# A change to a kernel

A Trainium2 kernel in raw Bass. Each change is traced through the code before it is run; then its result is given, and at the end why.

## The inputs

From the reference program:

~~~python
kernel_name = 'mk_macaron_d2_jaxref_r8_c91a48'
~~~

The reference program's inputs, by name, type and shape:

~~~text
L0_attn_x: float32 [2, 1024, 256]
L0_attn_w_qkv: float32 [6144, 256]
L0_attn_w_out: float32 [256, 2048]
L0_ffn_w_gate_up: float32 [2048, 256]
L0_ffn_w_proj: float32 [256, 1024]
L1_attn_W_Q: float32 [256, 256]
L1_attn_W_K: float32 [256, 256]
L1_attn_W_V: float32 [256, 256]
L1_ffn_gate_w: float32 [8, 256]
L1_ffn_gate_b: float32 [8]
L1_ffn_W1: float32 [8, 128, 256]
L1_ffn_W2: float32 [8, 256, 128]
L1_ffn_W3: float32 [8, 128, 256]
L1_ffn_Ws1: float32 [128, 256]
L1_ffn_Ws2: float32 [256, 128]
L1_ffn_Ws3: float32 [128, 256]
~~~

## The kernel

This version passes the check below. Parts that the changes do not touch are left out, as marked.

~~~python
import math
from collections import namedtuple
import numpy as np
import concourse.bass as bass
from concourse import mybir
from concourse.alu_op_type import AluOpType as ALU
B, S, D = 2, 1024, 256
P = 128
TT = S // P
DC = D // P
HALF = 512
NHALF = S // HALF
TPH = HALF // P
HEADS, HD = 16, 128
PAIRS = HEADS // 2
FF = 4 * D
FT = FF // P
# ... lines 18 to 23 left out
RMS_EPS = float(np.finfo(np.float32).eps)
SM_SCALE = 1.0 / math.sqrt(HD)
def shape_tables():
# ... lines 27 to 33 left out
    half = D // 2
# ... lines 35 to 39 left out
    down = (f(1.0) / scale).astype(f)
# ... lines 41 to 49 left out
class Signal:
    def __init__(self, sem, stages, per_pair, per_head, first):
        self.sem, self.stages, self.per_pair, self.per_head, self.first = sem, stages, per_pair, per_head, first
# ... lines 53 to 59 left out
    def before(self, b, stage):
        return sum(B * count for count, _ in self.stages[:stage]) + b * self.stages[stage][0]
    def in_pair(self, p, i):
        return self.first + p * self.per_pair + i
    def in_head(self, n, i):
        return n * self.per_head + i
def build_program(nc, x, w_qkv, w_out, w_gu, w_proj, W_Q, W_K, W_V, gate_w, gate_b, W1, W2, W3, Ws1, Ws2, Ws3,
                  t_rope, t_xpos, t_decay, t_small, t_ident, t_ones, out):
    f32, f32r, bf16, fp16 = mybir.dt.float32, mybir.dt.float32r, mybir.dt.bfloat16, mybir.dt.float16
# ... lines 69 to 72 left out
    place = {"at": base}
    size_of = {f32: 4, f32r: 4, bf16: 2, fp16: 2}
    def sb(name, shape, dt):
        n = size_of[dt]
        for s in shape[1:]:
            n *= s
        t = nc.alloc_sbuf_tensor_at(name, list(shape), dt, offset=place["at"])
        place["at"] += -(-n // 32) * 32
        return t
# ... lines 82 to 127 left out
    ones = small[:, 0:1]
# ... lines 129 to 149 left out
    q_thr = sb("q_thr", [P, NG], f32)
    top_setup = place["at"]
# ... lines 152 to 157 stand in the diff
    sq_sum = sb("sq_sum", [P, NHALF, 2, HALF], f32)
    ms4 = sb("ms4", [P, TT], f32)
    inv05 = sb("inv05", [P, TT], f32)
    top_ffn = place["at"]
    place["at"] = phase0
    lgT = sb("lgT", [NE, S], f32)
# ... lines 164 to 195 left out
    top_ret = place["at"]
    place["at"] = wffn_at
    at_lo = sb("at_lo", [P, TT, HALF], f32r)
    assert place["at"] <= wffn_at + 16384
    place["at"] = top_setup
    w_all = [sb("w_all0", [P, HEADS, D], f32)]
    place["at"] = max(place["at"], top_moe)
# ... lines 203 to 217 stand in the diff
    oT_hi = sb("oT_hi", [P, 2, D], f32r)
    oT_lo = sb("oT_lo", [P, 2, D], f32r)
# ... lines 220 to 225 stand in the diff
    nbias = sb("nbias", [P, 16], f32)
    rsum = sb("rsum", [P, 16], f32)
# ... lines 228 to 230 left out
    rope = sb("rope", [P, 2, S], f32)
    top_att = place["at"]
# ... lines 233 to 240 left out
    X_STAGES = [(TT, TT), (HEADS * TT, 2 * TT), (TT, TT), (NX * TT, NX * TT), (TT, TT), (NX * TT, NX * TT)]
    LN_X = [FFN_X[0], ATT_X, FFN_X[1], MOE_X[0], RET_X, MOE_X[1]]
    NLN = len(LN_X)
    def x_final(b, l, t):
        if l in (4, NLN):
            return x_added.before(0, l - 1) + TPH * down_no[NX - 1, NHALF * b + t // TPH] + t % TPH + 1
        return x_added.at(b, LN_X[l] - TT + t + 1)
    PHASES = [(b, half) for b in range(B) for half in range(NHALF)]
    NS = len(PHASES) * FT
    AFTER_UP = {2: 0, 3: 1, 5: 2, 7: 3}
# ... lines 251 to 257 stand in the diff
    BLOCKS = SLOTS // 4
    PV_LAG = 7
    P_EXP = 15
    QKO = [2, 3, 0, 1]
    PRE_QKO = [2, 0, 3, 1]
    QK_READY = {0: 3, 4: 4, 8: 7, 12: 8}
    W_ORDER = [1, 0, 2]
    Side = namedtuple("Side", "name d i bank after")
# ... lines 266 to 283 left out
    SIDES = {}
    SIDES["even"] = {**always,
        11: [Side("wo", 0, 0, 7, op7)],
        12: [Side("qk", 1, 3, 6, ("qk", 1, 2)), Side("op", 0, 0, 7, ("wo", 0, 0))]}
    SIDES["odd"] = {**always,
        1: [Side("w", 1, 1, 7, op2)],
        2: [Side("qk", 0, 6, 6, ("qk", 0, 5)), Side(*op3, 7, ("w", 1, 1))],
        7: [Side("w", 1, 0, 7, op5)],
        8: [Side("qk", 1, 1, 6, ("qk", 1, 0)), Side(*op6, 7, ("w", 1, 0))],
# ... lines 293 to 300 stand in the diff
        5: [Side("ln", 1, 1, 7, ("ln", 1, 0))],
        6: [Side("ln", 1, 2, 6, ("qk", 0, 7))],
        7: [Side("v", 0, 2, 7, ("ln", 1, 1))],
        8: [Side("qk", 1, 0, 6, ("ln", 1, 2)), Side("v", 0, 3, 7, ("v", 0, 2))],
        9: [Side("ln", 1, 3, 7, ("v", 0, 3))],
        10: [Side("qk", 1, 1, 6, ("qk", 1, 0)), Side("v", 1, 0, 7, ("ln", 1, 3))],
# ... lines 307 to 339 left out
    with ctx:
        def signal(name, per_b=0, per_pair=0, stages=1, per_head=0, first=0):
            parts = [(per_b // stages, per_b // stages)] * stages if isinstance(per_b, int) else per_b
            return Signal(ctx.enter_context(nc.semaphore(name)), parts, per_pair, per_head, first)
        two_banks = [ctx.enter_context(nc.psum_tensor(f"banks{i}", [P, 2 * HALF], f32)) for i in range(4)]
        bank = [two_banks[i // 2][:, (i % 2) * HALF:(i % 2 + 1) * HALF] for i in range(8)]
# ... lines 346 to 354 left out
        x_added = signal("x_added", X_STAGES, SLOTS, first=B * TT)
# ... lines 356 to 366 left out
        sq_psum, ms_ready, inv_ready = (signal(n, per_head=len(PHASES)) for n in ("sq_psum", "ms_ready", "inv_ready"))
# ... lines 368 to 391 left out
        w_psum, w_hi_done, w_lo_done = (signal(n, per_head=3) for n in ("w_psum", "w_hi_done", "w_lo_done"))
        wo_psum, wo_hi_done, wo_lo_done = (signal(n, per_head=1) for n in ("wo_psum", "wo_hi_done", "wo_lo_done"))
        rope_shift = signal("rope_shift", 0, 2 * 8)
        qk_psum, rope_cos_done, rope_b, rope_sum, qk_hi, qk_lo = (
            signal(n, 0, 8) for n in ("qk_psum", "rope_cos_done", "rope_b", "rope_sum", "qk_hi", "qk_lo"))
        v_psum, v_hi_done, v_lo_done = (signal(n, 0, 4) for n in ("v_psum", "v_hi_done", "v_lo_done"))
# ... lines 398 to 542 left out
        def _(pool):
            def rsqrt_ln(b, l, half):
                pool.wait_ge(ln_var.sem, ln_var.at(b, NHALF * l + half + 1))
                tiles = slice(half * TPH, (half + 1) * TPH)
                nc.gpsimd.tensor_tensor(rstd[:, b, tiles], ve[:, b, tiles], neg_half[:, tiles], ALU.pow).then_inc(ln_rstd.sem, 1)
# ... lines 548 to 550 left out
            def ffn(f, l):
                def lo(s):
                    pool.wait_ge(h_hi_done.sem, h_hi_done.in_head(f, s + 1))
                    at = (slice(None), s // FT % NHALF, s % FT, slice(None))
                    nc.gpsimd.tensor_tensor(hT_lo[at], ff_h[:, s % 3, :], fl(hT_hi[at]), ALU.subtract).then_inc(h_lo_pool.sem, 1)
                def sum_squares(s):
# ... lines 557 to 563 left out
                    nc.gpsimd.tensor_tensor(sq_sum[:, phase % NHALF, ht % 2, :], sq_sum[:, phase % NHALF, (ht - 1) % 2, :], ff_sq[:, s % 2, :],
                                            ALU.add).then_inc(sq_added.sem, 1)
                def rsqrt_rms(phase):
                    pool.wait_ge(ms_ready.sem, ms_ready.in_head(f, phase + 1))
                    tiles = slice(phase % NHALF * TPH, (phase % NHALF + 1) * TPH)
                    nc.gpsimd.tensor_tensor(inv05[:, tiles], ms4[:, tiles], neg_half[:, tiles], ALU.pow).then_inc(inv_ready.sem, 1)
# ... lines 570 to 593 left out
            def rope_lo(j, c):
                r, k = j // 4, QKO[j % 4]
                cols = slice(k % 2 * HALF, (k % 2 + 1) * HALF)
                pool.wait_ge(qk_hi.sem, c(qk_hi, j + 1))
                nc.gpsimd.tensor_tensor(QK_lo[:, r, k // 2, cols], rp_q[:, j % 2, :], QK_hi[:, r, k // 2, cols],
                                        ALU.subtract).then_inc(qk_lo.sem, 1)
            def attention_pair(body, base):
# ... lines 601 to 604 left out
                def probs_lo(z, d):
                    k = ((base + d) * SLOTS + z) % 3
                    pool.wait_ge(ph_done.sem, of(ph_done, z + 1, d))
                    nc.gpsimd.tensor_tensor(Pl[:, z % 4, :], Pm[:, k, :], Ph[:, z % 4, :], ALU.subtract).then_inc(pl_done.sem, 1)
                def sides_of(s):
                    if s >= 0:
                        return [side for side in SIDES[body][s] if side.name == "qk"]
                    if has_before(body):
                        return [side._replace(d=side.d - 1) for side in SIDES[body_of(base - 1)][s + SLOTS] if side.name == "qk"]
                    return []
                for s in range(SLOTS if has_slots(body) else 1):
                    if has_slots(body):
                        for side in sides_of(s - 1):
                            c = (lambda sig, i, d=side.d: of(sig, i, d))
                            pool.wait_ge(rope_sum.sem, c(rope_sum, side.i - 1))
                            rope_sine(side.i, c)
                    if s:
                        probs_lo(s - 1, 0)
# ... lines 623 to 631 stand in the diff
            def attention():
                pool.wait_ge(rope_in.sem, 16)
                def pre(sig, i):
                    return sig.in_pair(0, i)
                for j in range(4):
                    if j >= 2:
                        pool.wait_ge(rope_sum.sem, pre(rope_sum, j - 1))
                    rope_sine(j, pre, PRE_QKO)
                for half in range(NHALF):
                    rsqrt_ln(1, 1, half)
                attention_pair("first", 0)
                attention_pair("second", 1)
                for p in range(2, NP - 1):
                    attention_pair("odd" if p % B else "even", p)
                attention_pair("last", NP - 1)
                attention_pair("tail", NP)
            def experts(m, l):
                rsqrt_ln(1, l, 0)
                rsqrt_ln(1, l, 1)
                for i, (e, c) in enumerate(UPS):
                    slot = (m * NX + e) % LAG
                    pool.wait_ge(mo_hi_done.sem, mo_hi_done.in_head(m, i + 1))
                    nc.gpsimd.tensor_tensor(mT_lo[:, slot, c, :], mo_h[:, i % 2, :], mT_hi[:, slot, c, :],
                                            ALU.subtract).then_inc(mo_lo_done.sem, 1)
# ... lines 656 to 658 left out
            def rotation(b, groups):
                for g in groups:
# ... lines 661 to 663 left out
                    nc.gpsimd.tensor_tensor(rot[:, g % 2, 0, :], rot[:, g % 2, 0, :], rot[:, g % 2, 1, :], ALU.subtract).then_inc(r_even.sem, 1)
                    for n, (which, chunk) in enumerate(((2, 1), (0, 0))):
                        pool.wait_ge(r_qhi.sem, r_qhi.at(b, 2 * g + n + 1))
                        nc.gpsimd.tensor_tensor(rq_lo[:, m, chunk, cols], rot[:, g % 2, which, :], fl(rq_hi[:, m, chunk, cols]),
                                                ALU.subtract).then_inc(r_qlo.sem, 1)
            def retention(b, l):
# ... lines 670 to 673 left out
                for i, (nh, mt, c0) in enumerate(RET_STEPS):
                    pool.wait_ge(r_athi.sem, r_athi.at(b, i + 1))
                    nc.gpsimd.tensor_tensor(at_lo[:, mt, c0:], ra_[:, i % 4, c0:], fl(at_hi[:, mt, c0:]),
                                            ALU.subtract).then_inc(r_atlo.sem, 1)
# ... lines 678 to 688 left out
        def _(act):
# ... lines 690 to 722 left out
            def ffn(f, l):
# ... lines 724 to 728 left out
                def hi(s):
                    act.wait_ge(h_ready.sem, h_ready.in_head(f, s + 1))
                    nc.scalar.activation(hT_hi[:, s // FT % NHALF, s % FT, :], ff_h[:, s % 3, :], copy).then_inc(h_hi_done.sem, 1)
                def square(s):
                    phase, ht = s // FT, s % FT
                    if ht > 2:
                        act.wait_ge(sq_added.sem, sq_added.in_head(f, phase * (FT - 1) + ht - 2))
                    elif ht and phase:
                        act.wait_ge(sq_added.sem, sq_added.in_head(f, phase * (FT - 1)))
                    to = ff_sq[:, s % 2, :] if ht else sq_sum[:, phase % NHALF, 0, :]
                    nc.scalar.activation(to, ff_h[:, s % 3, :], ACT.Square).then_inc(h_sq_done.sem, 1)
                for s in range(NS):
                    phase, ht = s // FT, s % FT
                    silu(s)
                    if s:
                        hi(s - 1)
                        square(s - 1)
                    if phase == 0 and ht == 3:
                        ln_hi(0, l, 1)
                    if phase in (1, 2) and ht == 6:
# ... lines 749 to 760 stand in the diff
                act.wait_ge(w_psum.sem, ready)
                act.wait_ge(w_scales.sem, N_SCALES)
                nc.scalar.activation(aT_hi[:, m].rearrange("p c o -> p (c o)"), src, copy,
                                     scale=w_inv[:, m:m + 1]).then_inc(w_hi_done.sem, 1)
            def values_hi(k, i, src, ready):
                act.wait_ge(v_psum.sem, ready)
                nc.scalar.activation(V_hi[:, k, 2 * i:2 * i + 2, :].rearrange("p t o -> p (t o)"), src, copy).then_inc(v_hi_done.sem, 1)
# ... lines 768 to 771 left out
            def rope_hi(j, summed, order=QKO):
                r, k = j // 4, order[j % 4]
                act.wait_ge(rope_sum.sem, summed)
                nc.scalar.activation(QK_hi[:, r, k // 2, k % 2 * HALF:(k % 2 + 1) * HALF], rp_q[:, j % 2, :],
                                     copy).then_inc(qk_hi.sem, 1)
            def attention_pair(body, base):
# ... lines 778 to 834 left out
                for s in range(SLOTS if has_slots(body) else TAIL):
# ... lines 836 to 841 left out
                    if has_slots(body):
                        if s == 0 and body == "first":
                            rope_hi(3, of(rope_sum, 4))
                        for side in sides_of(s - 2):
                            rope_hi(side.i, of(rope_sum, side.i + 1, side.d))
# ... lines 847 to 849 left out
            def attention():
                def pre(sig, i):
# ... lines 852 to 866 stand in the diff
                    attention_pair("odd" if p % B else "even", p)
                attention_pair("last", NP - 1)
                attention_pair("tail", NP)
# ... lines 870 to 915 left out
            def retention_weights_hi(part):
                act.wait_ge(ret_in.sem, 16 * 3)
                if part == 2:
                    nc.scalar.activation(r_hi[:, part], r_raw[:, part], copy, scale=l_inv[:, 2:3]).then_inc(r_hi_done.sem, 1)
# ... lines 920 to 964 left out
        def _(dve):
# ... lines 966 to 970 left out
            def ln_variance(b, l, half):
                step = [(NHALF * l + half) * N_LN_STEPS]
                tiles = slice(half * TPH, (half + 1) * TPH)
# ... lines 974 to 990 left out
            def ln_normalise(b, l, half, tiles=range(TPH)):
                dve.wait_ge(ln_rstd.sem, ln_rstd.at(b, NHALF * l + half + 1))
                for t in (half * TPH + j for j in tiles):
                    nc.vector.tensor_scalar(XN[:, t, :], X[:, b, t, :], mean[:, b, t:t + 1], rstd[:, b, t:t + 1],
                                            ALU.subtract, ALU.mult).then_inc(xn_ready.sem, 1)
# ... lines 996 to 1001 left out
            def part(i, n, q):
# ... lines 1003 to 1064 left out
            def gate_weights_split():
                nc.vector.tensor_scalar(gwT_hi[:], gwT[:], w_inv[:, 3:4], None, ALU.mult).then_inc(gw_split.sem, 1)
                dve.wait_ge(gw_split.sem, 1)
                nc.vector.scalar_tensor_tensor(gwT_lo[:], gwT[:], w_inv[:, 3:4], gwT_hi[:], ALU.mult, ALU.subtract).then_inc(gw_split.sem, 1)
            def late_norm_sums():
                dve.wait_ge(l_squared.sem, N_SQUARES)
                nc.vector.tensor_reduce(l_sum[:, 0:2], l_sq[:], AX, ALU.add).then_inc(l_step.sem, 1)
                nc.vector.tensor_tensor(l_sum[:, 2:3], l_sq_r[:, 0:1], l_sq_r[:, 1:2], ALU.add).then_inc(l_step.sem, 1)
# ... lines 1073 to 1094 left out
            def expert_weights_lo(q):
                dve.wait_ge(mo_whi.sem, 2 * q + 1)
                nc.vector.scalar_tensor_tensor(w13_lo[q % LAG][:].rearrange("p a c i -> p (a c i)"), bank[6], l_inv[:, 0:1],
                                               w13_hi[q % LAG][:].rearrange("p a c i -> p (a c i)"), ALU.mult,
                                               ALU.subtract).then_inc(mo_wlo.sem, 1)
                dve.wait_ge(mo_whi.sem, 2 * q + 2)
                nc.vector.scalar_tensor_tensor(w2_lo[q % LAG][:], bank[7][:, 0:D], l_inv[:, 1:2], w2_hi[q % LAG][:],
                                               ALU.mult, ALU.subtract).then_inc(mo_wlo.sem, 1)
            def ffn(f, l):
# ... lines 1104 to 1113 left out
                def lo(s):
                    dve.wait_ge(h_hi_done.sem, h_hi_done.in_head(f, s + 1))
                    at = (slice(None), s // FT % NHALF, s % FT, slice(None))
                    nc.vector.tensor_tensor(hT_lo[at], ff_h[:, s % 3, :], fl(hT_hi[at]), ALU.subtract).then_inc(h_lo_done.sem, 1)
# ... lines 1118 to 1124 stand in the diff
                    src = bank[END_BANKS[f][j] if phase == len(PHASES) - 1 else 4 + j % 2]
                    dve.wait_ge(inv_ready.sem, inv_ready.in_head(f, phase + 1))
                    dve.wait_ge(down_ready.sem, down_ready.in_head(f, phase * TPH + j + 1))
                    nc.vector.scalar_tensor_tensor(X[:, b, t, :], src[:, 0:D], inv05[:, t:t + 1], X[:, b, t, :],
                                                   ALU.mult, ALU.add).then_inc(x_added.sem, 1)
                    ln_statistics(b, l + 1, t)
                ln_variance(0, l, 1)
                for s in range(NS):
# ... lines 1133 to 1175 left out
                    if f == 1 and phase == 1:
                        if ht == 1:
                            late_norm_maximum()
                        if ht == 4:
# ... lines 1180 to 1196 stand in the diff
                nc.vector.scalar_tensor_tensor(aT_lo[:, m].rearrange("p c o -> p (c o)"), src, w_inv[:, m:m + 1],
                                               aT_hi[:, m].rearrange("p c o -> p (c o)"), ALU.mult,
                                               ALU.subtract).then_inc(w_lo_done.sem, 1)
            def values_lo(k, i, src, ready):
                dve.wait_ge(v_hi_done.sem, ready)
                to, of = (x[:, k, 2 * i:2 * i + 2, :].rearrange("p t o -> p (t o)") for x in (V_lo, V_hi))
                nc.vector.tensor_tensor(to, src, of, ALU.subtract).then_inc(v_lo_done.sem, 1)
            def rope_cos(j, src, shifted, order=QKO):
                half = order[j % 4] % 2
                dve.wait_ge(rope_shift.sem, shifted)
                nc.vector.tensor_tensor(src, src, rope[:, 0, half * HALF:(half + 1) * HALF], ALU.mult).then_inc(rope_cos_done.sem, 1)
            def rope_add(j, src, c):
# ... lines 1209 to 1214 stand in the diff
                def of_head(sig, i, d=0):
                    return sig.in_head((base + d) // B, i)
                def maximum(z):
# ... lines 1218 to 1220 left out
                    nc.vector.tensor_scalar(nbias[:, z:z + 1], nmax[:, z:z + 1], s_scale[:], P_EXP * math.log(2.0),
                                            ALU.mult, ALU.add).then_inc(bias_done.sem, 1)
# ... lines 1223 to 1225 left out
                def out_lo(w, d):
                    dve.wait_ge(o_hi_done.sem, of(o_hi_done, w + 1, d))
                    nc.vector.tensor_tensor(O_lo[:], bank[4 + w % 2], fl(O_hi[:]), ALU.subtract).then_inc(o_lo_done.sem, 1)
                def second_part(side):
                    src = bank[side.bank]
                    if side.name == "qk":
                        rope_cos(side.i, src, of(rope_shift, 2 * (side.i + 1), side.d))
                        dve.wait_ge(qk_lo.sem, of(qk_lo, side.i - 1, side.d))
# ... lines 1234 to 1241 left out
                    elif side.name == "wo":
                        dve.wait_ge(wo_hi_done.sem, of_head(wo_hi_done, 1))
                        nc.vector.scalar_tensor_tensor(oT_lo[:].rearrange("p r d -> p (r d)"), src, w_back[:, 2:3],
                                                       fl(oT_hi[:].rearrange("p r d -> p (r d)")), ALU.mult,
                                                       ALU.subtract).then_inc(wo_lo_done.sem, 1)
                def add_head(side):
                    dve.wait_ge(op_psum.sem, of(op_psum, side.i + 1, side.d))
                    dve.wait_ge(rinv_done.sem, of(rinv_done, side.i // 2 + 1, side.d))
                    for j in range(2):
# ... lines 1251 to 1253 left out
                        nc.vector.scalar_tensor_tensor(X[:, of_x, t, :], bank[side.bank][:, j * D:(j + 1) * D], rinv[:, q:q + 1],
                                                       X[:, of_x, t, :], ALU.mult, ALU.add).then_inc(x_added.sem, 1)
                        if body in ("last", "tail") and side.d < 0 and q >= TT:
                            ln_statistics(of_x, 2, t)
# ... lines 1258 to 1263 stand in the diff
                        second_part(side if s else side._replace(d=side.d - 1))
                    if body != "tail" and block_done(s, body):
# ... lines 1266 to 1269 left out
                        if s > 1 and has_slots(body):
                            sum_inverse(s // 4 - 1, 0)
# ... lines 1272 to 1309 stand in the diff
                    attention_pair("odd" if p % B else "even", p)
                attention_pair("last", NP - 1)
                attention_pair("tail", NP)
# ... lines 1313 to 1359 left out
            def experts(m, l):
# ... lines 1361 to 1367 left out
                def add(n):
                    e, c = DOWNS[n]
                    b, half = c // NHALF, c % NHALF
                    for i in range(2):
                        dve.wait_ge(mo_down.sem, mo_down.in_head(m, 2 * n + i + 1))
                        src = bank[down_bank[n] + i]
                        for j in range(2):
                            t = half * TPH + 2 * i + j
                            weight = dw05[:, b, t, e:e + 1] if e < NE else mo_back05[:]
                            nc.vector.scalar_tensor_tensor(X[:, b, t, :], src[:, j * D:(j + 1) * D], weight, X[:, b, t, :],
                                                           ALU.mult, ALU.add).then_inc(x_added.sem, 1)
                            if m == 0 and e == NX - 1:
                                ln_statistics(b, l + 1, t)
# ... lines 1381 to 1417 left out
            def retention_weights_lo(part):
# ... lines 1419 to 1425 left out
                for odd in range(2):
                    cols = slice(odd * P, (odd + 1) * P)
                    dve.wait_ge(r_hi_done.sem, 2 * part + odd + 1)
                    nc.vector.scalar_tensor_tensor(r_lo[:, part, :, cols], raw[:, :, :, odd], l_inv[:, 2:3], r_hi[:, part, :, cols],
                                                   ALU.mult, ALU.subtract).then_inc(r_lo_done.sem, 1)
            def rotation(b, groups):
                for g in groups:
# ... lines 1433 to 1451 left out
                    nc.vector.tensor_tensor(to[:, 2, :], odd, to[:, 2, :], ALU.add).then_inc(r_odd.sem, 1)
            def retention(b, l):
                def v_lo(t):
                    dve.wait_ge(r_vhi.sem, r_vhi.at(b, t + 1))
                    nc.vector.tensor_tensor(rv_lo[:, t, :], bank[4 + t % 4][:, 0:D], fl(rv_hi[:, t, :]), ALU.subtract).then_inc(r_vlo.sem, 1)
# ... lines 1457 to 1466 left out
                def add(t):
                    dve.wait_ge(r_out.sem, r_out.at(b, t + 1))
                    nc.vector.scalar_tensor_tensor(X[:, b, t, :], bank[MIX_BANK[b][t]][:, 0:D], l_back[:, 2:3], X[:, b, t, :],
                                                   ALU.mult, ALU.add).then_inc(x_added.sem, 1)
                    ln_statistics(b, l + 1, t)
# ... lines 1472 to 1492 left out
                for t in range(TPH, TT):
                    add(t)
                    if t >= TPH + 2 and b == B - 1:
# ... lines 1496 to 1503 stand in the diff
            for b in range(B):
# ... lines 1505 to 1507 left out
        def _(pe):
            nc.disable_value_cache = False
            def split3(to, hi, lo, rhs_hi, rhs_lo, first, last):
# ... lines 1511 to 1529 left out
            for i, (c, r0) in enumerate(SETUP_GU):
# ... lines 1531 to 1533 left out
                pe.wait_ge(quant_step[r0 // FT].sem, N_QUANT)
# ... lines 1535 to 1549 left out
            def x_ready(b, l, half):
                pe.wait_ge(xT_done.sem, xT_done.at(b, l * LN_GROUPS + DC * (half + 1)))
            def ffn(f, l):
# ... lines 1553 to 1555 left out
                else:
                    pe.wait_ge(exp_done.sem, exp_done.in_pair(NP - 1, SLOTS))
# ... lines 1558 to 1571 left out
                def squares(phase):
                    pe.wait_ge(sq_added.sem, sq_added.in_head(f, (phase + 1) * (FT - 1)))
# ... lines 1574 to 1580 stand in the diff
                    n, half, rows = phase * TPH + j, phase % NHALF, slice(j * P, (j + 1) * P)
# ... lines 1582 to 1592 stand in the diff
                            s = phase * FT + ht
                            if ht in POOL_LO:
# ... lines 1595 to 1598 left out
                        last = nc.tensor.matmul(to[:, 0:D], hT_lo[:, half, ht, rows], WpT[:, ht, :], start=False, stop=ht == FT - 1)
                    last.then_inc(down_ready.sem, 1)
                for s in range(NS):
                    phase, ht = s // FT, s % FT
                    up(s)
                    if phase == 0 and ht == 2:
                        if f:
                            pe.wait_ge(x_added.sem, x_added.before(0, l))
# ... lines 1607 to 1622 left out
                    if phase and ht == SQUARES_AFTER:
                        squares(phase - 1)
                    if phase and ht in AFTER_UP:
                        down(phase - 1, AFTER_UP[ht])
                if f == 0:
                    for i in range(3):
# ... lines 1629 to 1644 stand in the diff
                    for r in range(2):
                        last = nc.tensor.transpose(to[:, (c * 2 + r) * P:(c * 2 + r + 1) * P],
                                                   a_raw[:, m, r, c * P:(c + 1) * P], ident[:])
                last.then_inc(w_psum.sem, 1)
            def project(b, j, to, order=QKO):
                r, m, half = j // 4, order[j % 4] // 2, order[j % 4] % 2
                head = slice(r * HD, (r + 1) * HD)
                for c in range(DC):
                    last = split3(to, aT_hi[:, m, c, head], aT_lo[:, m, c, head], x16[:, b, c, half, 0, :], x16[:, b, c, half, 1, :],
                                  c == 0, c == DC - 1)
                last.then_inc(qk_psum.sem, 1)
            def values(b, i, to):
                for t in (2 * i, 2 * i + 1):
                    half, rows = t // TPH, slice(t % TPH * P, (t % TPH + 1) * P)
                    for c in range(DC):
                        last = split3(to[:, t % 2 * 2 * HD:(t % 2 + 1) * 2 * HD], x16[:, b, c, half, 0, rows], x16[:, b, c, half, 1, rows],
                                      aT_hi[:, 2, c, :], aT_lo[:, 2, c, :], c == 0, c == DC - 1)
                last.then_inc(v_psum.sem, 1)
            def attention_pair(body, base):
# ... lines 1664 to 1667 left out
                def scores_of(z):
                    r, q = z // TT, slice(z % TT * P, (z % TT + 1) * P)
                    if z in QK_READY:
                        pe.wait_ge(qk_lo.sem, of(qk_lo, QK_READY[z]))
# ... lines 1672 to 1682 left out
                def times_v(part, d):
# ... lines 1684 to 1692 left out
                    if w == 0:
                        pe.wait_ge(v_lo_done.sem, of(v_lo_done, quarter + 1, d))
                    for kt in (2 * quarter, 2 * quarter + 1):
                        done = split3(bank[4 + w % 2], V_hi[:, (base + d) % 2, kt, hw], V_lo[:, (base + d) % 2, kt, hw], PT_hi[:, w % 2, kt, :], PT_lo[:, w % 2, kt, :],
                                      kt == 0, kt == TT - 1)
# ... lines 1698 to 1704 stand in the diff
                    elif name == "v":
                        pe.wait_ge(v_lo_done.sem, of(v_lo_done, i + 1, d))
                    elif name == "w":
                        pe.wait_ge(w_lo_done.sem, of_head(w_lo_done, W_ORDER.index(i) + 1, d))
                    elif name == "ln":
# ... lines 1710 to 1713 left out
                def side_work(side):
                    to, d, i = bank[side.bank], side.d, side.i
                    bank_free(side.after)
                    if side.name == "qk":
                        pe.wait_ge(w_lo_done.sem, of_head(w_lo_done, W_ORDER.index(QKO[i % 4] // 2) + 1, d))
# ... lines 1719 to 1746 left out
                for s in range(SLOTS if has_slots(body) else TAIL):
                    if has_slots(body):
                        scores_of(s)
                    part, d = pv_part(s)
                    if has_before(body) if d else has_slots(body):
# ... lines 1752 to 1772 stand in the diff
                    split3(two_banks[z][:, cols], QK_hi[:, 0, 0, q], QK_lo[:, 0, 0, q], QK_hi[:, 0, 1, cols], QK_lo[:, 0, 1, cols], True, True)
                attention_pair("first", 0)
                attention_pair("second", 1)
                for p in range(2, NP - 1):
                    attention_pair("odd" if p % B else "even", p)
                attention_pair("last", NP - 1)
                attention_pair("tail", NP)
            def expert_weights(q):
                k = N_NORM_LOADS + q
                pe.wait_ge(moe_in[k % 2].sem, 48 * (k // 2 + 1))
                if q:
                    pe.wait_ge(mo_wlo.sem, 2 * q)
                for a in range(2):
                    for c in range(DC):
                        last = nc.tensor.transpose(bank[6][:, (a * DC + c) * EI:(a * DC + c + 1) * EI],
                                                   moe_raw[:, k % 2, a, c * P:(c + 1) * P], ident[:])
                last.then_inc(mo_wT.sem, 1)
                for c in range(DC):
                    last = nc.tensor.transpose(bank[7][:, c * P:(c + 1) * P], moe_raw[:, k % 2, 2, c * EI:(c + 1) * EI], ident[:])
                last.then_inc(mo_wT.sem, 1)
            def experts(m, l):
# ... lines 1794 to 1808 left out
                def down(n):
# ... lines 1810 to 1820 left out
                    for i in range(2):
                        if down_before[n] is not None:
                            pe.wait_ge(x_added.sem, x0 + 4 * down_before[n] + 2 * (i + 1))
# ... lines 1824 to 1896 left out
            def retention(b, l):
# ... lines 1898 to 1918 left out
                def mix(t):
# ... lines 1920 to 1922 left out
                    elif t < TPH + 2:
                        pe.wait_ge(x_added.sem, x_added.at(b, RET_X + t - 3))
# ... lines 1925 to 1935 left out
                pe.wait_ge(x_added.sem, x_added.before(b, l))
# ... lines 1937 to 1949 left out
                pe.wait_ge(x_added.sem, x_added.at(b, RET_X + TPH))
# ... lines 1951 to 1957 left out
                for t in range(TPH, TT):
                    mix(t)
                    if t >= TPH + 2 and b == B - 1:
# ... lines 1961 to 1968 stand in the diff
            for b in range(B):
# ... lines 1970 to 1987 left out
~~~

## The check

Each version is built for the chip and then run in the instruction-level simulator with its race detector on. The run must end, and the outputs must be finite and agree with the reference within bounds. A version can fail by a data race, a semaphore race, a deadlock, NaN or inf, wrong values, a read of memory that it has not written, or a refusal by the build. The simulator fills memory that was never written with NaN and refuses most reads of bytes that still belong to an earlier tile.

## Change 1, to the kernel above

~~~diff
--- before.py
+++ after.py
@@ -152,6 +152,7 @@
     place["at"] = phase0
     ff_s = sb("ff_s", [P, 2, HALF], f32)
     ff_h = sb("ff_h", [P, 3, HALF], f32)
+    hT_at = place["at"]
     hT_hi = sb("hT_hi", [P, NHALF, FT, HALF], f32r)
     hT_lo = sb("hT_lo", [P, NHALF, FT, HALF], f32r)
     ff_sq = sb("ff_sq", [P, 2, HALF], f32)
@@ -203,15 +204,15 @@
     w_all += [sb(f"w_all{m}", [P, HEADS, D], f32) for m in (1, 2)]
     top_norm = place["at"]
     place["at"] = phase0
-    PT_hi = sb("PT_hi", [P, 2, TT, HALF], fp16)
-    PT_lo = sb("PT_lo", [P, 2, TT, HALF], fp16)
+    Pl = sb("Pl", [P, 4, S], fp16)
+    place["at"] = hT_at
     QK_hi = sb("QK_hi", [P, 2, 2, S], fp16)
     QK_lo = sb("QK_lo", [P, 2, 2, S], fp16)
+    PT_hi = sb("PT_hi", [P, 2, TT, HALF], fp16)
     V_hi = sb("V_hi", [P, 2, TT, 2 * HD], fp16)
     V_lo = sb("V_lo", [P, 2, TT, 2 * HD], fp16)
+    PT_lo = sb("PT_lo", [P, 2, TT, HALF], fp16)
     Ph = sb("Ph", [P, 4, S], fp16)
-    Pl = sb("Pl", [P, 4, S], fp16)
-    rp_q = sb("rp_q", [P, 2, HALF], f32)
     place["at"] = max(place["at"], top_ffn)
     aT_hi = sb("aT_hi", [P, 3, DC, 2 * HD], fp16)
     aT_lo = sb("aT_lo", [P, 3, DC, 2 * HD], fp16)
@@ -220,6 +221,7 @@
     O_hi = sb("O_hi", [P, HALF], f32r)
     O_lo = sb("O_lo", [P, HALF], f32r)
     Pm = sb("Pm", [P, 3, S], f32)
+    rp_q = sb("rp_q", [P, 2, HALF], f32)
     rp_s = sb("rp_s", [P, 2, HALF], f32)
     rp_b = sb("rp_b", [P, 2, HALF], f32)
     nmax = sb("nmax", [P, 16], f32)
@@ -251,7 +253,8 @@
     SQUARES_AFTER = 2
     POOL_LO = (2, 4, 6)
     N_POOL_LO = len(POOL_LO)
-    END_BANKS = [(4, 6, 7, 5), (4, 2, 3, 5)]
+    END_BANKS = [(7, 6, 7, 6), (4, 2, 3, 5)]
+    END_SQUARES = [6, 5]
     def lo_by_pool(s):
         return s // FT * N_POOL_LO + sum(ht < s % FT for ht in POOL_LO)
     SLOTS = 2 * TT
@@ -293,8 +296,8 @@
         9: [Side("w", 1, 2, 7, op6)],
         10: [Side("qk", 1, 2, 6, ("qk", 1, 1)), Side(*op7, 7, ("w", 1, 2))]}
     SIDES["first"] = {
-        0: [Side("qk", 0, 4, 6, ("v", 0, 1))],
-        1: [Side("qk", 0, 5, 7, ("v", 0, 0))],
+        0: [Side("qk", 0, 4, 6, ("ffn", 0, 3))],
+        1: [Side("qk", 0, 5, 7, ("ffn", 0, 2))],
         2: [Side("qk", 0, 6, 6, ("qk", 0, 4))],
         3: [Side("ln", 1, 0, 7, ("qk", 0, 5))],
         4: [Side("qk", 0, 7, 6, ("qk", 0, 6))],
@@ -623,9 +626,9 @@
                     elif has_before(body):
                         probs_lo(SLOTS - 1, -1)
                     if has_slots(body):
-                        if s == 0 and body == "first":
-                            rope_lo(3, of)
                         for side in sides_of(s - 3):
+                            if body == "first" and side.d == 0:
+                                continue
                             rope_lo(side.i, lambda sig, i, d=side.d: of(sig, i, d))
                     if body == "last" and s == 8:
                         rsqrt_ln(0, 2, 0)
@@ -749,12 +752,15 @@
                         ln_hi(1, l, phase - 1)
                     if phase == 3 and ht in (3, 7):
                         ln_hi(0, l + 1, ht // 4)
-                hi(NS - 1)
-                square(NS - 1)
                 if f == 0:
-                    for i in range(3):
-                        weights_hi(W_ORDER[i], bank[i], w_psum.in_head(0, i + 1))
+                    weights_hi(W_ORDER[0], bank[0], w_psum.in_head(0, 1))
+                    hi(NS - 1)
+                    weights_hi(W_ORDER[1], bank[1], w_psum.in_head(0, 2))
+                    square(NS - 1)
+                    weights_hi(W_ORDER[2], bank[2], w_psum.in_head(0, 3))
                 else:
+                    hi(NS - 1)
+                    square(NS - 1)
                     expert_weights_hi(0)
                     expert_weights_hi(1)
             def weights_hi(m, src, ready):
@@ -852,15 +858,15 @@
                     return sig.in_pair(0, i)
                 rope_shift_step(0, bank[3], pre(qk_psum, 1))
                 rope_shift_step(1, bank[0], pre(qk_psum, 2))
-                values_hi(0, 0, bank[7], pre(v_psum, 1))
                 rope_hi(0, pre(rope_sum, 1), PRE_QKO)
-                rope_hi(1, pre(rope_sum, 2), PRE_QKO)
-                values_hi(0, 1, bank[6], pre(v_psum, 2))
                 act.wait_ge(rope_b.sem, pre(rope_b, 1))
                 rope_shift_step(2, bank[4], pre(qk_psum, 3))
+                rope_hi(1, pre(rope_sum, 2), PRE_QKO)
                 act.wait_ge(rope_b.sem, pre(rope_b, 2))
                 rope_shift_step(3, bank[5], pre(qk_psum, 4))
+                values_hi(0, 0, bank[1], pre(v_psum, 1))
                 rope_hi(2, pre(rope_sum, 3), PRE_QKO)
+                values_hi(0, 1, bank[2], pre(v_psum, 2))
                 attention_pair("first", 0)
                 attention_pair("second", 1)
                 for p in range(2, NP - 1):
@@ -1118,7 +1124,7 @@
                 def mean_squares(phase):
                     dve.wait_ge(sq_psum.sem, sq_psum.in_head(f, phase + 1))
                     tiles = slice(phase % NHALF * TPH, (phase % NHALF + 1) * TPH)
-                    nc.vector.tensor_scalar(ms4[:, tiles], bank[5][:, D:D + TPH], 4.0 / FF, 4 * RMS_EPS, ALU.mult, ALU.add).then_inc(ms_ready.sem, 1)
+                    nc.vector.tensor_scalar(ms4[:, tiles], bank[END_SQUARES[f] if phase == len(PHASES) - 1 else 5][:, D:D + TPH], 4.0 / FF, 4 * RMS_EPS, ALU.mult, ALU.add).then_inc(ms_ready.sem, 1)
                 def add(phase, j):
                     b, half = PHASES[phase]
                     t = half * TPH + j
@@ -1180,17 +1186,21 @@
                             late_norm_guarded()
                     if f == 1 and phase == 2 and ht == 2:
                         late_scales()
+                if f == 0:
+                    weights_lo(W_ORDER[0], bank[0], w_hi_done.in_head(0, 1))
+                    lo(NS - 1)
+                    weights_lo(W_ORDER[1], bank[1], w_hi_done.in_head(0, 2))
+                    add(len(PHASES) - 2, 3)
+                    weights_lo(W_ORDER[2], bank[2], w_hi_done.in_head(0, 3))
+                    mean_squares(len(PHASES) - 1)
+                    return (lambda j: add(len(PHASES) - 1, j))
                 lo(NS - 1)
                 add(len(PHASES) - 2, 3)
-                if f == 0:
-                    for i in range(3):
-                        weights_lo(W_ORDER[i], bank[i], w_hi_done.in_head(0, i + 1))
-                else:
-                    expert_weights_lo(0)
+                expert_weights_lo(0)
                 mean_squares(len(PHASES) - 1)
                 for j in range(TPH):
                     add(len(PHASES) - 1, j)
-                    if f and j == 1:
+                    if j == 1:
                         expert_weights_lo(1)
             def weights_lo(m, src, ready):
                 dve.wait_ge(w_hi_done.sem, ready)
@@ -1209,6 +1219,11 @@
                 dve.wait_ge(rope_cos_done.sem, c(rope_cos_done, j + 1))
                 dve.wait_ge(rope_b.sem, c(rope_b, j + 1))
                 nc.vector.tensor_tensor(rp_q[:, j % 2, :], src, rp_b[:, j % 2, :], ALU.add).then_inc(rope_sum.sem, 1)
+            def first_rope_lo(j):
+                k = (PRE_QKO if j < 4 else QKO)[j % 4]
+                part = (slice(None), j // 4, k // 2, slice(k % 2 * HALF, (k % 2 + 1) * HALF))
+                dve.wait_ge(qk_hi.sem, qk_hi.in_pair(0, j + 1))
+                nc.vector.tensor_tensor(QK_lo[part], rp_q[:, j % 2, :], QK_hi[part], ALU.subtract).then_inc(qk_lo.sem, 1)
             def attention_pair(body, base):
                 def of(sig, i, d=0):
                     return sig.in_pair(base + d, i)
@@ -1258,6 +1273,12 @@
                 for s in range(SLOTS if has_slots(body) else TAIL):
                     if has_slots(body):
                         maximum(s)
+                    if body == "first" and s == 0:
+                        first_rope_lo(3)
+                    if body == "first" and s >= 2:
+                        for side in SIDES["first"][s - 2]:
+                            if side.name == "qk" and side.d == 0:
+                                first_rope_lo(side.i)
                     if body == "tail" and block_done(s, body):
                         out_lo(*block_done(s, body))
                     for side in SIDES[body][s - 1] if s else SIDES[body_of(base - 1)][SLOTS - 1] if has_before(body) else []:
@@ -1272,38 +1293,35 @@
                     for side in SIDES[body][s]:
                         if side.name == "op":
                             add_head(side)
-                    if body == "first" and s in (1, 4):
-                        ln_normalise(1, 1, (1, 4).index(s))
+                    if body == "first" and s < NHALF:
+                        ln_variance(1, 1, s)
+                    if body == "first" and 1 <= s <= 4:
+                        ln_normalise(1, 1, (s - 1) // 2, range((s - 1) % 2 * 2, (s - 1) % 2 * 2 + 2))
                     if body == "last" and s == 7:
                         ln_variance(0, 2, 0)
                     if body == "last" and s == 9:
                         ln_normalise(0, 2, 0)
-            def attention():
+            def attention(last_down):
                 def pre(sig, i):
                     return sig.in_pair(0, i)
-                def rope_lo(j):
-                    k = PRE_QKO[j]
-                    part = (slice(None), 0, k // 2, slice(k % 2 * HALF, (k % 2 + 1) * HALF))
-                    dve.wait_ge(qk_hi.sem, pre(qk_hi, j + 1))
-                    nc.vector.tensor_tensor(QK_lo[part], rp_q[:, j % 2, :], QK_hi[part], ALU.subtract).then_inc(qk_lo.sem, 1)
                 dve.wait_ge(rope_in.sem, 16)
                 rope_cos(0, bank[3], pre(rope_shift, 2), PRE_QKO)
+                last_down(0)
+                rope_add(0, bank[3], pre)
                 rope_cos(1, bank[0], pre(rope_shift, 4), PRE_QKO)
-                rope_add(0, bank[3], pre)
                 rope_add(1, bank[0], pre)
-                values_lo(0, 0, bank[7], pre(v_hi_done, 1))
-                rope_lo(0)
-                rope_lo(1)
+                first_rope_lo(0)
                 rope_cos(2, bank[4], pre(rope_shift, 6), PRE_QKO)
-                dve.wait_ge(qk_lo.sem, pre(qk_lo, 1))
+                last_down(1)
+                first_rope_lo(1)
                 rope_add(2, bank[4], pre)
-                rope_lo(2)
-                values_lo(0, 1, bank[6], pre(v_hi_done, 2))
                 rope_cos(3, bank[5], pre(rope_shift, 8), PRE_QKO)
-                dve.wait_ge(qk_lo.sem, pre(qk_lo, 2))
+                values_lo(0, 0, bank[1], pre(v_hi_done, 1))
+                first_rope_lo(2)
                 rope_add(3, bank[5], pre)
-                for half in range(NHALF):
-                    ln_variance(1, 1, half)
+                values_lo(0, 1, bank[2], pre(v_hi_done, 2))
+                for j in (2, 3):
+                    last_down(j)
                 attention_pair("first", 0)
                 attention_pair("second", 1)
                 for p in range(2, NP - 1):
@@ -1496,8 +1514,7 @@
                         expert_weights_lo(NX + t - TPH - 2)
             for t in range(TPH, TT):
                 ln_statistics(0, 0, t)
-            ffn(0, 0)
-            attention()
+            attention(ffn(0, 0))
             ffn(1, 2)
             experts(0, 3)
             rotation(0, (0, 1))
@@ -1574,7 +1591,7 @@
                     if phase:
                         pe.wait_ge(x_added.sem, x_added.before(0, l) + TPH * phase)
                     for j in range(TPH):
-                        last = nc.tensor.matmul(bank[5][:, D + j:D + j + 1], sq_sum[:, phase % NHALF, (FT - 1) % 2, j * P:(j + 1) * P], ones,
+                        last = nc.tensor.matmul(bank[END_SQUARES[f] if phase == len(PHASES) - 1 else 5][:, D + j:D + j + 1], sq_sum[:, phase % NHALF, (FT - 1) % 2, j * P:(j + 1) * P], ones,
                                                 start=True, stop=True)
                     last.then_inc(sq_psum.sem, 1)
                 def down(phase, j):
@@ -1582,11 +1599,9 @@
                     to = bank[4 + j % 2]
                     if phase == len(PHASES) - 1:
                         to = bank[END_BANKS[f][j]]
-                        if j == 1 and f == 0:
-                            x_ready(0, l + 1, 1)
-                    if n >= 2 and (phase < len(PHASES) - 1 or j == 0):
+                    if n >= 2 and (phase < len(PHASES) - 1 or j == 0 or f == 0):
                         pe.wait_ge(x_added.sem, x_added.before(0, l) + n - 1)
-                    if (END_BANKS[f][j] if phase == len(PHASES) - 1 else 4 + j % 2) == 5:
+                    if (END_BANKS[f][j] == END_SQUARES[f] if phase == len(PHASES) - 1 else j % 2):
                         pe.wait_ge(ms_ready.sem, ms_ready.in_head(f, phase + 1))
                     for ht in range(FT):
                         if j == 0:
@@ -1629,16 +1644,17 @@
                         pe.wait_ge(h_ready.sem, h_ready.in_head(f, NS - 1 + i // 2))
                         pe.wait_ge(a_in[W_ORDER[i]].sem, a_in[W_ORDER[i]].in_head(0, 16))
                         weights(W_ORDER[i], bank[i])
-                else:
                     x_ready(0, l + 1, 1)
-                    expert_weights(0)
+                    return (lambda j: down(len(PHASES) - 1, j)), (lambda: squares(len(PHASES) - 1))
+                x_ready(0, l + 1, 1)
+                expert_weights(0)
                 down(len(PHASES) - 1, 0)
                 squares(len(PHASES) - 1)
                 for j in range(1, TPH):
-                    if f and j == 1:
+                    if j == 1:
                         pe.wait_ge(h_ready.sem, h_ready.in_head(f, NS))
                     down(len(PHASES) - 1, j)
-                    if f and j == 1:
+                    if j == 1:
                         expert_weights(1)
             def weights(m, to):
                 for c in range(DC):
@@ -1698,7 +1714,9 @@
                     done.then_inc(pv_done.sem, 1)
                 def bank_free(after):
                     name, d, i = after
-                    if name == "op":
+                    if name == "ffn":
+                        pe.wait_ge(x_added.sem, x_added.before(0, 1) - TPH + i + 1)
+                    elif name == "op":
                         pe.wait_ge(x_added.sem, of(x_added, 2 * (i + 1), d))
                     elif name == "qk":
                         pe.wait_ge(rope_sum.sem, of(rope_sum, i + 1, d))
@@ -1752,21 +1770,25 @@
                         times_v(part, d)
                     for side in SIDES[body][s]:
                         side_work(side)
-            def attention():
+            def attention(ffn_end):
+                last_down, last_squares = ffn_end
                 def pre(sig, i):
                     return sig.in_pair(0, i)
-                x_ready(0, 1, 0)
+                last_down(0)
                 pe.wait_ge(w_lo_done.sem, w_lo_done.in_head(0, 1))
                 project(0, 0, bank[3], PRE_QKO)
                 pe.wait_ge(w_lo_done.sem, w_lo_done.in_head(0, 2))
                 project(0, 1, bank[0], PRE_QKO)
-                pe.wait_ge(x_added.sem, x_added.before(0, 1))
+                last_squares()
+                pe.wait_ge(x_added.sem, x_added.before(0, 1) - TPH)
+                project(0, 2, bank[4], PRE_QKO)
+                last_down(1)
+                project(0, 3, bank[5], PRE_QKO)
                 pe.wait_ge(w_lo_done.sem, w_lo_done.in_head(0, 3))
-                values(0, 0, bank[7])
-                values(0, 1, bank[6])
-                x_ready(0, 1, 1)
-                project(0, 2, bank[4], PRE_QKO)
-                project(0, 3, bank[5], PRE_QKO)
+                values(0, 0, bank[1])
+                last_down(2)
+                values(0, 1, bank[2])
+                last_down(3)
                 pe.wait_ge(qk_lo.sem, pre(qk_lo, 2))
                 for z in range(2):
                     q, cols = slice(z * P, (z + 1) * P), slice(0, HALF)
@@ -1961,8 +1983,7 @@
                         if t == TPH + 2:
                             x_ready(of_x, l_next, 1)
                         expert_weights(NX + t - TPH - 2)
-            ffn(0, 0)
-            attention()
+            attention(ffn(0, 0))
             ffn(1, 2)
             experts(0, 3)
             rotation(0, (0, 1))
~~~

### Trace

1. Diff inventory, in order.
- Layout: Pl moves to phase0. QK, PT, V and Ph restart at `hT_at`. rp_q moves above top_ffn.
- END_BANKS[0] becomes (7,6,7,6), and END_SQUARES = [6,5] is new.
- SIDES["first"] slots 0 and 1 wait on "ffn" instead of "v".
- Pool: skips `rope_lo` for first-pair sides with d == 0, and for tile 3.
- ACT: `weights_hi` is interleaved with hi/square(31). In the preamble, values_hi reads banks 1 and 2 instead of 7 and 6.
- DVE: `mean_squares` takes its bank from END_SQUARES; `ffn(0)` returns its last adds; `first_rope_lo` is new; ln_variance moves into slots 0 and 1 and ln_normalise is split over slots 1–4; the preamble is reordered.
- PE: `squares` and `down` use new banks and waits; `ffn(0)` returns down and squares; there is an "ffn" branch in `bank_free`; the preamble is reordered and values go to banks 1 and 2.
- Two call sites become `attention(ffn(0, 0))`.

2. Layout, in bytes from phase0.
- FFN: ff_s 0–4096, ff_h to 10240, hT_hi to 43008 (half 1 from 26624), hT_lo to 75776 (half 1 from 59392), ff_sq to 79872, sq_sum to 88064 (half 1 from 83968), ms4 and inv05 to 88128.
- Attention: Pl 0–8192, QK_hi/lo 10240–26624, PT_hi to 43008, V_hi/lo to 59392, PT_lo to 75776, Ph to 83968.
- Which live FFN data is overlaid while the delayed `down(3, j)` runs? Phase 3 uses half 1 only, which lies under PT_hi and PT_lo. Those are written after probabilities exist, hence after PE has passed `last_down(3)`. QK and V lie over half 0, last read by down(2,3), which precedes project(0,0) on PE; the first QK_hi write waits on `rope_sum` behind that projection. sq_sum[:,1], ms4 and inv05 are not overlaid. The overlay holds.
- rp_q adds 4096 bytes above top_ffn. The total cannot be formed from the printed lines.

3. Do the FFN endings on the engines wait in a circle?
- PE: weights into banks 0, 1, 2 (h_ready 31, 31, 32), x_ready(0,1,1), down(3,0) into bank 7, P0, P1, squares(3).
- ACT: weights_hi 1, hi(31), weights_hi 2, square(31), weights_hi 3.
- DVE: weights_lo 1, lo(31), weights_lo 2, add(2,3), weights_lo 3, mean_squares(3).
- down(3,0) needs h_lo_done 20 from lo(31), which needs only w_hi_done 1 and hi(31). squares(3) needs sq_added 28 and x_added 12, and add(2,3) supplies the twelfth. mean_squares then meets sq_psum 4. No cycle appears.

4. Banks 6 and 7.
- `x_ready(0, l + 1, 1)` now precedes down(3,0), so the transposed x tiles are out first.
- squares(3) writes bank 6 columns 256–259. down(3,1) targets bank 6; `END_BANKS[f][j] == END_SQUARES[f]` is 6 == 6, so it waits for ms_ready 4.
- down(3,2) reuses bank 7: n = 14, wait for x_added 13, which is add(3,0). down(3,3) reuses bank 6: wait for 14, which is add(3,1).
- For f = 1, j = 3 gives 5 == 5, and in earlier phases `j % 2` selects bank 5 as before.
- Slot 0 "ffn",3: 16 − 4 + 3 + 1 = 16, add(3,3), frees bank 6. Slot 1 "ffn",2 gives 15 and frees bank 7.

5. DVE preamble: cos0, add(3,0), sum0, cos1, sum1, lo0, cos2, add(3,1), lo1, sum2, cos3, values_lo(0,0), lo2, sum3, values_lo(0,1), add(3,2), add(3,3).
- The old waits on qk_lo 1 and 2 before rope_add 2 and 3 are gone. Can sum2 overwrite rp_q[:,0] while lo0 reads it? `rope_add(2)` waits for rope_cos_done 3, whose increment comes from cos2, queued after lo0. The Trainium skill's page on PSUM describes the VectorE queue as strict FIFO, and an engine-attached increment fires on completion, so lo0 is finished. ACT's read of the same tile is covered by lo0's wait for qk_hi 1. sum3 is covered the same way through cos3.
- add(3,1) needs down_ready 14. PE reaches down(3,1) after P2, which needs only x_added 12, so progress continues.

6. The moved values on PE. The order is P2 (bank 4), D1 (6), P3 (5), wait w_lo_done 3, V0 (`bank[1]`), D2 (7), V1 (`bank[2]`), D3 (6), wait `qk_lo` 2, then `split3(two_banks[z][:, cols], ...)` for z = 0, 1 with cols 0:512.
- Since `bank[i] = two_banks[i // 2][:, (i % 2) * HALF:...]`, z = 0 writes bank 0 and z = 1 writes bank 2.
- Bank 0: its last reader is sum1, ahead of lo1, whose increment is qk_lo 2. Closed.
- Bank 1: `scores_of(0)` waits for QK_READY[0] = 3, i.e. lo2, queued after values_lo(0,0). Closed for the full row of score 0.
- Bank 2: the readers of V1 are ACT `values_hi(0, 1, bank[2], ...)` and DVE `values_lo(0, 1, bank[2], ...)`. What keeps score 1 behind them?

7. Candidates for bank 2, each with its value.
- `qk_lo` ≥ 2 is met by lo1, five DVE instructions before sum3 and well ahead of values_lo(0,1).
- D3's x_added ≥ 14 is met by add(3,1), before lo1. D3's ms_ready is older, and its lo waits exist only for j == 0.
- w_lo_done 3 precedes V0.
- No v_hi_done or v_lo_done wait stands between V1 and the score; only the `q, cols` line stands between the loop header and the split3 line.
- So on PE the sequence "V1 into bank 2, D3 into bank 6, score 1 into bank 2" has no wait for V1's evacuation. In the old order values used banks 7 and 6, and bank 2's last reader was weights_lo 3, covered by w_lo_done 3. The move to bank 2 lost that cover.

8. Effect: the score-1 matmul writes all 512 columns of bank 2 on 128 partitions while ACT and DVE reads of the same bytes may be pending. ACT issues values_hi(0,1) only after rope_hi(2), which waits for sum2. DVE reaches values_lo(0,1) after sum3. Nothing returns from either to PE. This is a write after read between engines, and the Trainium skill's PSUM page also names simultaneous access by two engines to one bank and quadrant as a collision.

9. Remaining places. With Pool skipping d == 0 sides of "first", DVE lo3 comes at s = 0 and lo 4, 5, 6, 7 at s = 2, 3, 4, 6, one increment each; rope_add(4) at s = 1 follows lo2 and is closed. ln_variance(1,1,0) runs after the ffn adds in DVE order, and the Pool rsqrt waits for ln_var. ln_normalise covers tiles 0–3 of each half over s = 1–4.

10. Weighing: no deadlock or stale overlay was found on the printed lines. Bank 2 is unordered on every schedule, because the missing edge is in the program; whether the values are also corrupted depends on timing. The forecast is a data race on bank 2 between the preamble's second score matmul and the V1 evacuations.

Verdict before the run: it fails with a data race (chance of passing: 7 in 100).

### Result

The version failed with a data race.

~~~text
PsumBankConflict: PSUM bank conflict (core 0): PE WRITE(banks1) and the earlier Activation READ(banks1) both use PSUM bank 2, partitions 0-31, and nothing orders them: the earlier instruction is Activation instruction #149 and engine PE is only synchronized with Activation instructions through #144.
Prior Instruction I-3468 : ACT Activation wait:S[v_psum]>=2 out=[dt.float16@V_hi_173_set+512:[[4096, 128], [1, 512]]] in=[dt.float32@banks1_set:[[1024, 128], [1, 512]], 0, 1, 0] func=ActivationFunctionType.Copy  update:S[v_hi_done]++1
Current Instruction I-13011 :  PE Matmult out=[dt.float32@banks1_set:[[1024, 128], [1, 512]]] in=[dt.float16@QK_hi_170_set+1024:[[4096, 128], [1, 512]], dt.float16@QK_hi_170_set+128:[[4096, 128], [1, 128]]] start_tensor_calc=True stop_tensor_calc=False tile_size=(128, 128) tile_position=(0, 0) 
~~~

## Trying a fix

Step 7 found it: `banks1` is bank 2, and Activation #149 is `values_hi(0, 1)`; PE is synchronized only through #144. Score 1 needs `v_lo_done` 2. Separately, `ln_variance(1, 1, 1)` follows the slot-1 `rope_add(4)`, likely needing Pool's `rope_sine(4)`, which sits behind `rsqrt_ln(1, 1, 1)`: a circle.

~~~diff
--- before.py
+++ after.py
@@ -1294,6 +1294,7 @@
                         if side.name == "op":
                             add_head(side)
-                    if body == "first" and s < NHALF:
-                        ln_variance(1, 1, s)
+                    if body == "first" and s == 0:
+                        for half in range(NHALF):
+                            ln_variance(1, 1, half)
                     if body == "first" and 1 <= s <= 4:
                         ln_normalise(1, 1, (s - 1) // 2, range((s - 1) % 2 * 2, (s - 1) % 2 * 2 + 2))
@@ -1793,4 +1794,6 @@
                 for z in range(2):
                     q, cols = slice(z * P, (z + 1) * P), slice(0, HALF)
+                    if z:
+                        pe.wait_ge(v_lo_done.sem, pre(v_lo_done, 2))
                     split3(two_banks[z][:, cols], QK_hi[:, 0, 0, q], QK_lo[:, 0, 0, q], QK_hi[:, 0, 1, cols], QK_lo[:, 0, 1, cols], True, True)
                 attention_pair("first", 0)
~~~

`values_lo(0, 1)` waits for `v_hi_done` 2 before its increment, so one wait for `v_lo_done` 2 covers both readers of bank 2. Everything it needs from PE was issued before D3, so it adds no circle. Both variances in slot 0 release Pool before the slot-1 `rope_add(4)`; all their statistics come from earlier adds. Counts and space stay unchanged. The left-out guards on the DVE lo and norm steps remain the main risk. Chance of passing: 82 in 100.

The patched version passed the check.

The run confirms that both edits together pass the check; the patched version was not run on a chip. The `v_lo_done` wait cures the bank 2 fault: score 1 now waits for both readers, as it must. The deadlock in the try rests on the left-out body of `rope_sine`, and no run tested the `ln_variance` edit alone. That edit gives up the spread over slots 0 and 1. Placing `rsqrt_ln(1, 1, 1)` after Pool's `rope_sine(4)` would also break the inferred circle, but that rests on left-out lines too.

## Why change 1 failed

The rule that decides the case: the next writer of a PSUM bank must be ordered after every reader, on another engine, of what the bank holds in the quadrants that it writes. It comes from the Trainium skill's PSUM page and the message. Before the change, values used banks 7 and 6, and bank 2's weight readers were covered by `w_lo_done` 3.

On a chip, harm depends on timing: two engines on one bank and quadrant at once raise a collision with wrong read data, and the write may land before the read.

For the likely second fault, no run showed a deadlock. Its rule is that a producer must not be queued behind work that needs something which the waiting engine issues only after its wait for that producer.

The trace in hindsight. The forecast was right. Steps 6 and 7 decided it: they found bank 2 rewritten by score 1 and showed that `qk_lo` 2, x_added 14 and `w_lo_done` 3 all come too early. The message confirms the ACT reader; the DVE reader in step 8 follows from the code but is not named.

Step 9 stopped short at "the Pool rsqrt waits for ln_var". It did not ask what Pool holds back meanwhile, so step 10's "no deadlock" finding missed the likely circle through `rope_sine(4)`. The runs do not settle that: the race stopped the first, and the patched version had both edits. The SBUF growth left open in step 2 drew no build refusal.

To carry over. When a PSUM result moves to another bank, find the next writer of the same bank and quadrants and check that it is ordered after every reader of the new tenant. When a producer moves later into a loop, check what the engine that waits for it still owes that loop.
